# A change to a kernel

A Trainium2 kernel in raw Bass. Each change is traced through the code before it is run; then its result is given, and at the end why.

## The inputs

From the reference program:

~~~python
kernel_name = 'mk_macaron_d1_jaxref_r8_0da64a'
_drawn_inputs = setup_inputs
def setup_inputs(seed: int=0):
    np.random.seed(seed)
    _w = jnp.asarray
    def _L0_attn_setup():
        import jax, jax.numpy as jnp
        import numpy as np
        BATCH, SEQ, D_EMBED, N_HEADS, D_HEAD = (1, 256, 128, 16, 64)
        MASK_VAL = 10000000000.0
        key = jax.random.key(seed)
        ks = jax.random.split(key, 5)
        s = 1.0 / np.sqrt(D_EMBED).astype(np.float32)
        return {'x': jax.random.normal(ks[0], (BATCH, SEQ, D_EMBED), jnp.float32), 'W_Q': jax.random.normal(ks[1], (N_HEADS, D_HEAD, D_EMBED), jnp.float32) * s, 'W_K': jax.random.normal(ks[2], (N_HEADS, D_HEAD, D_EMBED), jnp.float32) * s, 'W_V': jax.random.normal(ks[3], (N_HEADS, D_HEAD, D_EMBED), jnp.float32) * s, 'W_O': jax.random.normal(ks[4], (N_HEADS, D_EMBED, D_HEAD), jnp.float32) * s}
    _L0_attn_in = _L0_attn_setup()
    def _L0_ffn_setup():
        import jax, jax.numpy as jnp
        import numpy as np
        NEG_INF = jnp.float32(-1000000000.0)
        def _router(x, Wr, br, top_k=2):
            logits = jnp.einsum('bsd,de->bse', x, Wr) + br
            _, top_idx = jax.lax.top_k(logits, top_k)
            num_experts = logits.shape[-1]
            mask = jnp.any(top_idx[..., None] == jnp.arange(num_experts), axis=-2)
            sparse_logits = jnp.where(mask, logits, NEG_INF)
            weights = jax.nn.softmax(sparse_logits, axis=-1)
            return (weights, top_idx, mask)
        key = jax.random.key(seed)
        ks = jax.random.split(key, 8)
        B, S, D, E, H = (4, 256, 128, 8, 512)
        sd = 1.0 / np.sqrt(D)
        sh = 1.0 / np.sqrt(H)
        x = jax.random.normal(ks[0], (B, S, D), dtype=jnp.float32)
        Wr = jax.random.normal(ks[1], (D, E), dtype=jnp.float32) * sd
        br = jnp.zeros((E,), dtype=jnp.float32)
        W1 = jax.random.normal(ks[2], (E, D, H), dtype=jnp.float32) * sd
        b1 = jnp.zeros((E, H), dtype=jnp.float32)
        W2 = jax.random.normal(ks[3], (E, H, D), dtype=jnp.float32) * sh
        b2 = jnp.zeros((E, D), dtype=jnp.float32)
        return {'x': x, 'Wr': Wr, 'br': br, 'W1': W1, 'b1': b1, 'W2': W2, 'b2': b2}
    _L0_ffn_in = _L0_ffn_setup()
    _d = {'L0_attn_x': _L0_attn_in['x'], 'L0_attn_W_Q': _L0_attn_in['W_Q'], 'L0_attn_W_K': _L0_attn_in['W_K'], 'L0_attn_W_V': _L0_attn_in['W_V'], 'L0_attn_W_O': _L0_attn_in['W_O'], 'L0_ffn_Wr': _L0_ffn_in['Wr'], 'L0_ffn_br': _L0_ffn_in['br'], 'L0_ffn_W1': _L0_ffn_in['W1'], 'L0_ffn_b1': _L0_ffn_in['b1'], 'L0_ffn_W2': _L0_ffn_in['W2'], 'L0_ffn_b2': _L0_ffn_in['b2']}
    _x0 = _d['L0_attn_x']
    _d['L0_attn_x'] = jax.random.normal(jax.random.fold_in(jax.random.key(seed), 1), (8, 512, 128), dtype=_x0.dtype)
    del _x0
    return _d
def setup_inputs(seed=0):
    import zlib
    import numpy as np
    out = dict(_drawn_inputs(seed))
    spreads = {'L0_ffn_br': (0.0, 0.1), 'L0_ffn_b1': (0.0, 0.1), 'L0_ffn_b2': (0.0, 0.1)}
    factors = {}
    for name, (base, spread) in spreads.items():
        noise = np.random.default_rng([zlib.crc32(name.encode()), seed]).standard_normal(out[name].shape)
        drawn = base * np.exp(spread * noise) if base else spread * noise
        out[name] = jnp.asarray(drawn.astype(out[name].dtype))
    for name, factor in factors.items():
        out[name] = (out[name] * factor).astype(out[name].dtype)
    return out
~~~

## The kernel

This version passes the check below. Parts that the changes do not touch are left out, as marked.

~~~python
import concourse.bass as bass
from concourse import mybir
from contextlib import ExitStack
def macaron_block_kernel(
    nc: bass.Bass,
    x: bass.AP,
    w_q: bass.AP,
    w_k: bass.AP,
    w_v: bass.AP,
    w_o: bass.AP,
    w_r: bass.AP,
    b_r: bass.AP,
# ... lines 13 to 17 left out
):
# ... lines 19 to 24 left out
    AX = mybir.AxisListType
    P = 128
    BATCH, SEQ, D = x.shape
    HEADS, DH, _ = w_q.shape
    TOKENS = BATCH * SEQ
    TILES = TOKENS // P
    QT = SEQ // P
    PAIRS = HEADS // 2
    STEPS = BATCH * PAIRS
    EXPERTS, _, HIDDEN = w_1.shape
    CHUNKS = HIDDEN // P
    TOP = 2
# ... lines 37 to 39 left out
    R = 2
    TS = R * P
    ROW = D + 16
    TOK, BEST, GATE1, STEP = range(D, D + 4)
# ... lines 44 to 46 left out
    UNITS = [(0, range(0, 1)), (0, range(1, 3)), (0, range(3, 5)), (0, range(5, BATCH)), *((1, range(b, b + 1)) for b in range(BATCH))]
    U1 = 4
    TABLES = [[(0, full_tiles(3), range(0, 3)), (full_tiles(3), full_tiles(5), range(3, 5)), (full_tiles(5), NT, range(5, BATCH))],
              [(0, full_tiles(6), range(0, 6)), (full_tiles(6), full_tiles(7), range(6, 7)), (full_tiles(7), NT, range(7, BATCH))]]
    TURNS = [(TABLES[0][2][0],), ()]
# ... lines 52 to 63 left out
    with ctx:
        def sb(name, shape, dt=fp32):
            return ctx.enter_context(nc.sbuf_tensor(name, shape, dt))
        def sem(name):
            return ctx.enter_context(nc.semaphore(name))
        ident = sb("ident", [P, P])
        causal = sb("causal", [P, SEQ])
        before_bf = sb("before_bf", [P, P], bf16)
        ones_bf = sb("ones_bf", [P, P], bf16)
        ones = sb("ones", [P, P])
# ... lines 74 to 79 left out
        wr_sb = sb("wr_sb", [D, EXPERTS])
        br_bc = sb("br_bc", [P, EXPERTS])
# ... lines 82 to 93 left out
        xs = sb("xs", [P, TILES, D])
        lot = Lots("arena", 11776)
        xr0 = lot(TILES * ROW).rearrange("p (t d) -> p t d", t=TILES)
# ... lines 97 to 100 left out
        P_COL = [0, P, 3 * P, 6 * P]
# ... lines 102 to 128 left out
        mean = sb("mean", [P, TILES])
        half_var = sb("half_var", [P, TILES])
        rstd = sb("rstd", [P, TILES])
        shift = sb("shift", [P, TILES])
# ... lines 133 to 152 stand in the diff
        place_f = sb("place_f", [P, 2])
        own = sb("own", [P, EXPERTS])
        own_row = sb("own_row", [P, EXPERTS])
# ... lines 156 to 190 left out
        x_slots = [nc.dram_tensor(f"x_slots{f}", [SPARE + TS, ROW], fp32).ap() for f in range(2)]
# ... lines 192 to 195 left out
        psum = ctx.enter_context(nc.psum_tensor("psum", [P, 8, 512], fp32))
        bank = [psum[:, i, :] for i in range(8)]
        x_loaded = [sem(f"x_loaded{u}") for u in range(U1)]
# ... lines 199 to 205 stand in the diff
        chain = sem("chain")
        norm_ready = sem("norm_ready")
        xr_ready = sem("xr_ready")
        xrt_ps = sem("xrt_ps")
        xt_taken = sem("xt_taken")
        logits_ps = sem("logits_ps")
        logits_taken = sem("logits_taken")
        delta_ready = sem("delta_ready")
        exp_delta = sem("exp_delta")
        counts_ready = sem("counts_ready")
        places_ps = sem("places_ps")
        places_taken = sem("places_taken")
        routed = sem("routed")
# ... lines 219 to 222 left out
        order_ps = sem("order_ps")
        hits_ready = sem("hits_ready")
        facts_ps = sem("facts_ps")
        tabled = sem("tabled")
# ... lines 227 to 235 left out
        up_ps = sem("up_ps")
# ... lines 237 to 258 left out
        s_ps = sem("s_ps")
# ... lines 260 to 271 left out
        def wait(engine, semaphore, value):
            if value > 0:
                engine.wait_ge(semaphore, value)
        S_USES, PT_USES, PT_ACT, PT_DVE, V_PAIRS = 3, 5, 3, 2, 4
        def number_of(engine, table, n, most_it_can_be):
            _, values = nc.values_load_multi_w_load_instructions(
# ... lines 278 to 286 left out
        def tables(f, t):
            return f * len(TABLES[0]) + t + 1
        def stored(n):
            return 16 * (n // YRING + 1)
        def last_in_place(j, tiles):
            return [n for n in range(tiles) if n % YRING == j][-1]
        def batch_rows(rows, b):
            return rows[b * SEQ:(b + 1) * SEQ, :].rearrange("(t p) d -> p t d", p=P)
# ... lines 295 to 300 stand in the diff
        SCATTERED = 16 * TOP * QT
        def pair_cols(i):
            return slice(i % PAIRS * P, (i % PAIRS + 1) * P)
        LONG, SHORT, SIDES = bank[0:2], bank[2:4], bank[4:6]
        RING_A, RING_B, RING_C, O_BANK = bank[4:8]
# ... lines 306 to 311 stand in the diff
            both = (SIDES, SIDES, SHORT, LONG)[t]
            col = 2 * P if t == 0 else 0
            return both[h][:, col:col + (t + 1) * P]
# ... lines 315 to 333 left out
        def _(sp):
            def blank_rows(f, row):
                rows = x_slots[f][bass.ds(row, TS), :].rearrange("(p r) d -> p (r d)", r=R)
# ... lines 337 to 349 left out
            def blank_ends(f, first, experts):
                _, values = nc.values_load_multi_w_load_instructions(
# ... lines 352 to 420 left out
                    fetch_results(n - FETCH_AT)
            for b in range(NT - FETCH_AT, BATCH):
                fetch_results(b)
# ... lines 424 to 435 stand in the diff
            for rows in (xr0, *xr1):
                pool.memset(rows[:, :, STEP + 1:ROW], 0.0)
# ... lines 438 to 447 stand in the diff
            for f in range(2):
# ... lines 449 to 457 stand in the diff
            pool.iota(behind[:, :, :], pattern=[[TS, NT], [1, R]], base=TOKENS, channel_multiplier=R,
                      allow_small_or_imprecise_dtypes=True).then_inc(const_ready, 1)
            pool.wait_ge(const_ready, 2)
            pool.tensor_scalar(behind[:, :, :], behind[:, :, :], 1.0 / TOKENS, None, ALU.mult)
            pool.tensor_scalar(slot_no[:, :], slot_no[:, :], 0.5, None, ALU.add)
            pool.affine_select(out=causal[:, SEQ - P:SEQ], in_=causal[:, SEQ - P:SEQ], compare_op=ALU.is_ge, fill=MASKED, base=0,
                               pattern=[[-1, P]], channel_multiplier=1).then_inc(const_ready, 1)
            def put(u, k, t, done):
                f = UNITS[u][0]
                at_tile = unit_tiles(u).start + t
                pool.indirect_dma_start(
                    out=x_slots[f][:, :], out_offset=bass.IndirectOffsetOnAxis(ap=slot[f][:, k, at_tile:at_tile + 1], axis=0),
                    in_=rows_of(u)[:, t, :], in_offset=None).then_inc(done, 16)
            def join(b):
                pool.wait_ge(ya_loaded[b % 2], SCATTERED * (b // 2 + 1))
                batch = xs[:, b * QT:(b + 1) * QT, :]
                pool.tensor_tensor(batch, batch, xa[b % 2], ALU.add).then_inc(first_added, 1)
                pool.wait_ge(first_added, b)
                pool.tensor_tensor(batch, batch, xc[b % 2], ALU.add).then_inc(joined, 1)
            def all_stored(tiles):
                for j in range(YRING):
                    pool.wait_ge(y_stored[j], stored(last_in_place(j, tiles)))
# ... lines 480 to 484 left out
            def put_results(n):
                pool.wait_ge(y_ready, NT + n + 1)
                for r in range(R):
# ... lines 488 to 528 stand in the diff
                all_stored(tiles)
                pool.wait_ge(found, b + 1)
                for t in range(QT):
                    if b == 0:
                        pool.wait_ge(up_ps, 2 * tiles + 3 + t * 3 // 2)
                    for k in range(TOP):
                        fetch(b, t, k, tiles)
            for i in range(STEPS):
# ... lines 537 to 540 left out
                if s < QT and b + 2 < BATCH:
                    if s == 0:
                        pool.wait_ge(xat_ps, b + 1)
                        wait(pool, joined, b + 1)
# ... lines 545 to 571 left out
        def _(act):
# ... lines 573 to 575 left out
            def normalise(g):
                for t in range(g * QT, (g + 1) * QT):
                    ins = act.activation(xr0[:, t, 0:D], xs[:, t, :], ACT.Identity, bias=shift[:, t:t + 1], scale=rstd[:, t:t + 1])
                ins.then_inc(xr_ready, 1)
            def take_rows(g, source):
                act.wait_ge(xrt_ps, g + 1)
                wait(act, logits_ps, g - 1)
                act.activation(xt[g % 2][:, :], source, ACT.Copy).then_inc(xt_taken, 1)
            def take_gates(u):
                act.wait_ge(delta_ready, u + 1)
                width = unit_tiles(u).stop - unit_tiles(u).start
                act.activation(e_delta[:, 0:width], delta[:, 0:width], ACT.Exp).then_inc(exp_delta, 1)
            def take_weights(n):
                act.wait_ge(wt_ps, n + 1)
                cols = slice(n % 2 * 512, (n % 2 + 1) * 512)
                dst = (wq_hi, wk_hi, wv_hi, wo_t)[n // 2]
                act.activation(dst[:, cols], WT_BANKS[n % 3], ACT.Copy, scale=SCALE if n < 2 else 1.0).then_inc(wt_hi_ready, 1)
# ... lines 593 to 692 left out
                high_x(1, 1)
                high_w(1, 2)
            def normalise_unit(u):
# ... lines 696 to 716 stand in the diff
            attention()
            experts(1)
            for b in range(BATCH):
                act.wait_ge(combined, b + 1)
                act.dma_start(batch_rows(out_rows, b), xs[:, b * QT:(b + 1) * QT, :]).then_inc(out_stored, 16)
        @block.vector
        def _(dve):
            chained = [0]
            def mark(ins):
                chained[0] += 1
                ins.then_inc(chain, 1)
                return chained[0]
            def after(step):
                dve.wait_ge(chain, step)
            def link(ins):
                after(mark(ins))
            def go_on(work, steps=1):
                for n, _ in enumerate(work):
                    if n + 1 == steps:
                        return
            def finish(work):
                for _ in work:
                    pass
# ... lines 740 to 788 left out
            def normalise(tokens, dst, col, ready):
                for n in range(tokens.shape[1]):
                    ins = dve.tensor_scalar(dst[:, n, 0:D], tokens[:, n, :], mean[:, col + n:col + n + 1],
                                            rstd[:, col + n:col + n + 1], ALU.subtract, ALU.mult)
                    if n % QT == QT - 1:
                        ins.then_inc(ready, 1)
                    yield
            def width(u):
                return unit_tiles(u).stop - unit_tiles(u).start
            def wide(per_token, u):
                return per_token.rearrange("p (t o) -> p t o", o=1).broadcast_to([P, width(u), EXPERTS])
            def per_expert(row, u):
# ... lines 801 to 841 stand in the diff
                rows = rows_of(u)
                ahead = next_row[f][:, :]
                dve.wait_ge(places_ps, u + 1)
# ... lines 845 to 847 left out
                dve.tensor_tensor(ahead, ahead, source[:, w * EXPERTS:(w + 1) * EXPERTS], ALU.add).then_inc(places_taken, 1)
                yield
                dve.wait_ge(places_taken, u + 1)
# ... lines 851 to 860 left out
                    after(step)
                both = [P, TOP, w, EXPERTS]
                step = mark(dve.tensor_tensor(at[:, :, 0:w, :], hot[:, :, 0:w, :],
# ... lines 864 to 886 stand in the diff
                step = mark(dve.tensor_tensor(own_row[:, :], own[:, :], ahead[:, :], ALU.mult))
                yield
                after(step)
                step = mark(dve.tensor_reduce(own_end[:, :], own_row[:, :], AX.X, ALU.add))
# ... lines 891 to 898 left out
                else:
# ... lines 900 to 903 left out
                    dve.tensor_scalar(key_diag[:, :], ident[:, :], key[:, 0:1], None, ALU.mult).then_inc(key_ready, 1)
# ... lines 905 to 919 left out
            def order_tiles(f, t, source):
                n0, n1, _ = TABLES[f][t]
# ... lines 922 to 939 left out
            def write_table(f, t, source):
                n0, n1, _ = TABLES[f][t]
# ... lines 942 to 986 left out
            def split_weights(n):
                cols = slice(n % 2 * 512, (n % 2 + 1) * 512)
                hi, lo = ((wq_hi, wq_lo), (wk_hi, wk_lo), (wv_hi, wv_lo))[n // 2]
                dve.wait_ge(wt_hi_ready, n + 1)
                dve.scalar_tensor_tensor(out=lo[:, cols], in0=WT_BANKS[n % 3], scalar=SCALE if n < 2 else 1.0,
                                         in1=hi[:, cols].bitcast(fp32), op0=ALU.mult, op1=ALU.subtract,
                                         ).then_inc(wt_lo_ready, 1)
# ... lines 994 to 1004 left out
            def take_row(f, n, work=()):
# ... lines 1006 to 1024 left out
                ins = dve.tensor_tensor(gate[n % 4][:, :], share[:, :], row[:, :, GATE1], ALU.add)
# ... lines 1026 to 1041 left out
            def take_y(f, n, work=()):
                c = f * NT + n
                dve.wait_ge(y_ps, c + 1)
                dve.wait_ge(chain, b2_done[f, n])
                for r in range(R):
                    if r > 0:
                        go_on(work)
                    ins = dve.scalar_tensor_tensor(out=y_sb[n % YRING][:, r, :], in0=Y_BANKS[n % 2][:, r * D:(r + 1) * D],
                                                   scalar=gate[n % 4][:, r:r + 1], in1=b2g[f][n % 4][:, r, :],
                                                   op0=ALU.mult, op1=ALU.add)
                ins.then_inc(y_ready, 1)
            def split_for_attention(b):
                dve.wait_ge(xn_hi_ready, b + 1)
                dve.tensor_tensor(xn_lo[b % 2][:, :], RING_A, xn_hi[b % 2][:, :].bitcast(fp32),
                                  ALU.subtract).then_inc(xn_lo_ready, 1)
            def experts(f):
# ... lines 1058 to 1064 left out
                for n in range(f, NT):
                    turning = n + 1 in TURNS[f]
                    pace = 3 if f == 0 and n >= NT - 5 else 1
                    combining = f == 1 and n >= COMBINE_AT
# ... lines 1069 to 1087 stand in the diff
                        finish(work)
                    if f == 0 and n == NT - 4:
                        work = first_norm()
                    if f == 1 and n == 2:
# ... lines 1092 to 1111 left out
                    if f == 1 and n == 14:
                        finish(write_table(1, 2, AUX[:, 2 * P:]))
                    if f == 1 and n == COMBINE_AT:
                        work = chain_of(combine(0), combine(1))
                    if turning:
# ... lines 1117 to 1139 stand in the diff
                        go_on(work, pace)
                    go_on(among)
                    if n + 2 < NT and n + 2 not in TURNS[f]:
                        low_w(f, n + 2)
# ... lines 1144 to 1149 left out
            def split_q(i):
                dve.wait_ge(q_hi_ready, i + 1)
                dve.tensor_tensor(q_lo[i % 2][:, :], Q_BANK, q_hi[i % 2][:, :].bitcast(fp32), ALU.subtract).then_inc(qk_lo_ready, 1)
            def split_k(i):
                dve.wait_ge(k_hi_ready, i + 1)
                dve.tensor_tensor(k_lo[i % 2][:, :], K_BANK, k_hi[i % 2][:, :].bitcast(fp32), ALU.subtract).then_inc(qk_lo_ready, 1)
# ... lines 1156 to 1189 left out
            def combine(b):
                for k in range(TOP):
                    dve.wait_ge(ye_loaded[b], 16 * TOP)
                    ins = dve.tensor_tensor(batch_of(b), batch_of(b), ye[b][k], ALU.add)
# ... lines 1194 to 1293 left out
            def unit_moments(u):
                cols = unit_tiles(u)
                yield from moments(cols)
                dve.scalar_tensor_tensor(out=shift[:, cols], in0=mean[:, cols], scalar=-1.0, in1=rstd[:, cols],
                                         op0=ALU.mult, op1=ALU.mult).then_inc(norm_ready, 1)
                yield
            def unit_measures(u):
                dve.wait_ge(x_loaded[u], 16)
                yield from measure(xs[:, unit_tiles(u), :], unit_tiles(u).start)
            def name_tiles():
                dve.tensor_scalar(its_expert[:, 0:1], number[:, :], EXPERTS - 1, None, ALU.bitwise_and)
                link(dve.tensor_scalar(its_expert[:, 1:2], number[:, :], 3, None, ALU.logical_shift_right))
                dve.tensor_copy(number_f[:, :], number[:, :])
                link(dve.tensor_copy(place_f[:, :], its_expert[:, :]))
                dve.tensor_scalar(own[:, :], own_row[:, :], place_f[:, 0:1], None, ALU.is_equal)
                dve.tensor_scalar(facts[:, 1:2], place_f[:, 0:1], -1.0, float(EXPERTS), ALU.mult, ALU.add)
                dve.tensor_scalar(begins[:, :], place_f[:, 0:1], float(REGION), None, ALU.mult)
# ... lines 1311 to 1342 stand in the diff
            experts(1)
            for b in range(2, BATCH):
                finish(combine(b))
# ... lines 1346 to 1361 stand in the diff
                wide = w * EXPERTS
                pe.matmul(dst[:, 0:wide], before_bf[:, :], count_bf[:, 0:wide], start=True, stop=False)
                for t in range(1, w):
                    pe.matmul(dst[:, t * EXPERTS:wide], ones_bf[:, :], count_bf[:, 0:wide - t * EXPERTS],
# ... lines 1366 to 1369 left out
                ins.then_inc(places_ps, 1)
            def spread_keys(t, dst):
                pe.wait_ge(key_ready, t + 1)
                pe.matmul(dst[:, 0:P], ones[:, :], key_diag[:, :], start=True, stop=True).then_inc(keys_ps, 1)
            def order_tiles(f, t, dst):
                pe.wait_ge(there_ready, tables(f, t))
                ahead, of = (later_bf[:, :], ones_bf[:, 0:1]) if f else (before_bf[:, :], there_bf[:, :])
                pe.matmul(dst[:, 0:1], ahead, of, start=True, stop=True).then_inc(order_ps, 1)
            def list_tiles(f, t, dst):
                pe.wait_ge(hits_ready, tables(f, t))
                pe.matmul(dst[:, 8:8 + 3 * NT], ones[:, :], hits[:, :, :].rearrange("p i n -> p (i n)"), start=True, stop=True).then_inc(facts_ps, 1)
            def prepare_bias():
                rows = EXPERTS * CHUNKS
                pe.transpose(bank[5][:, 0:rows], b1_nat, ident[0:rows, 0:rows]).then_inc(bias_ps, 1)
            def prepare_weights(n):
                pe.wait_ge(w_loaded, 64)
                wait(pe, wt_hi_ready, n - 2)
                wait(pe, wt_lo_ready, min(n - 2, 6))
                for a in range(4):
                    j = 4 * (n % 2) + a
                    rows = (wq_nat, wk_nat, wv_nat)[n // 2][:, j, :] if n < 6 else wo_nat[:, 2 * j:2 * j + 2, :].rearrange("e a h -> e (a h)")
                    ins = pe.transpose(WT_BANKS[n % 3][:, a * P:(a + 1) * P], rows, ident[:, :])
                ins.then_inc(wt_ps, 1)
# ... lines 1393 to 1426 left out
            def know(f, n):
                if starts_table(f, n):
                    pe.wait_ge(tabled, tables(f, table_of(f, n)))
# ... lines 1430 to 1435 left out
            def experts(f):
                if f == 0:
                    transpose_x(f, 0)
                    know(f, 0)
                for n in range(f, NT):
# ... lines 1441 to 1467 stand in the diff
                        list_tiles(1, 1, AUX[:, 2 * P:])
                    if f == 1 and n == 4:
                        pe.wait_ge(tabled, tables(1, 1))
                        transpose_rows(15, rows_of(U1 + 7), AUX)
                    if f == 1 and n == 5:
                        logits(15, AUX, 0)
                    if f == 1 and n == 8:
                        pe.wait_ge(logits_taken, U1 + 8)
# ... lines 1476 to 1493 left out
            def project_v(c, ring):
# ... lines 1495 to 1498 left out
                rows = slice(c % QT * P, (c % QT + 1) * P)
# ... lines 1500 to 1548 left out
            def attend(i):
# ... lines 1550 to 1552 left out
                for k in range(QT):
                    for h in range(2):
                        m = slice(h * DH, (h + 1) * DH)
                        col = i % V_PAIRS * P + h * DH
# ... lines 1557 to 1566 left out
            def attention():
# ... lines 1568 to 1619 left out
                transposes(STEPS - 1)
                project_out(STEPS - 2)
                spread_keys(1, AUX)
# ... lines 1623 to 1654 stand in the diff
            pe.wait_ge(w2_loaded, 32)
            experts(0)
            attention()
# ... lines 1658 to 1672 left out
    for i, (shape, dtype) in enumerate(_OUTS):
# ... lines 1674 to 1678 left out
~~~

## The check

Each version is built for the chip and then run in the instruction-level simulator with its race detector on. The run must end, and the outputs must be finite and agree with the reference within bounds. A version can fail by a data race, a semaphore race, a deadlock, NaN or inf, wrong values, a read of memory that it has not written, or a refusal by the build. The simulator fills memory that was never written with NaN and refuses most reads of bytes that still belong to an earlier tile.

## Change 1, to the kernel above

~~~diff
--- before.py
+++ after.py
@@ -133,20 +133,22 @@
         ln_t = sb("ln_t", [P, TILES])
         xt = [sb(f"xt{i}", [D, SEQ]) for i in range(2)]
         tok = sb("tok", [P, TILES], i32)
-        rank = sb("rank", [P, EXPERTS])
         WIDE = max(len(batches) for _, batches in UNITS) * QT
-        logit, cand, eq, place = (sb(n, [P, WIDE, EXPERTS]) for n in ("logit", "cand", "eq", "place"))
+        logit, raw, top, place = (sb(n, [P, WIDE, EXPERTS]) for n in ("logit", "raw", "top", "place"))
+        top_no = sb("top_no", [P, WIDE, EXPERTS], mybir.dt.uint32)
+        assert EXPERTS == 8
+        expert_no = sb("expert_no", [P, EXPERTS])
+        wr_centred = sb("wr_centred", [D, EXPERTS])
         hot = sb("hot", [P, TOP, WIDE, EXPERTS])
         at = sb("at", [P, TOP, WIDE, EXPERTS])
         count_bf = sb("count_bf", [P, WIDE * EXPERTS], bf16)
-        most, key2, delta, e_delta, gate0 = (sb(n, [P, WIDE]) for n in ("most", "key2", "delta", "e_delta", "gate0"))
-        at_row = sb("at_row", [P, TOP, WIDE])
+        delta, e_delta, gate0 = (sb(n, [P, WIDE]) for n in ("delta", "e_delta", "gate0"))
         slot = [sb(f"slot{f}", [P, TOP, TILES], i32) for f in range(2)]
         REGION = TOKENS + TS
         SPARE = EXPERTS * REGION
         assert TOKENS // TS * EXPERTS == P
         next_row = [sb(f"next_row{f}", [P, EXPERTS]) for f in range(2)]
-        reached = sb("reached", [P, EXPERTS])
+        reached = [sb(f"reached{t}", [P, EXPERTS]) for t in range(2)]
         tile_no = sb("tile_no", [P, NT])
         number = sb("number", [P, 1], i32)
         its_expert = sb("its_expert", [P, 2], i32)
@@ -199,7 +201,10 @@
         router_w_loaded = sem("router_w_loaded")
         w_loaded = sem("w_loaded")
         w2_loaded = sem("w2_loaded")
+        ident_zero, ident_ready = sem("ident_zero"), sem("ident_ready")
         const_ready = sem("const_ready")
+        numbered = sem("numbered")
+        centre_ps, centred = sem("centre_ps"), sem("centred")
         zeros_ready = sem("zeros_ready")
         wt_ps, wt_hi_ready, wt_lo_ready = sem("wt_ps"), sem("wt_hi_ready"), sem("wt_lo_ready")
         bias_ps, bias_ready = sem("bias_ps"), sem("bias_ready")
@@ -295,6 +300,8 @@
         def unit_tiles(u):
             batches = UNITS[u][1]
             return slice(batches[0] * QT, (batches[-1] + 1) * QT)
+        def first_unit(g):
+            return [g in batches for _, batches in UNITS[:U1]].index(True)
         def rows_of(u):
             f, batches = UNITS[u]
             return xr1[batches[0] % 2] if f else xr0[:, unit_tiles(u), :]
@@ -306,6 +313,7 @@
         Q_BANK, K_BANK = bank[2:4]
         XT_BANK, AUX = bank[2], bank[3]
         WT_BANKS = [bank[0], bank[1], bank[2]]
+        LOGIT_BANKS = [bank[5], bank[0], bank[1], bank[5]]
         H_BANKS = [(bank[0], bank[1]), (bank[4], bank[5])]
         Y_BANKS = [bank[6], bank[7]]
         def score_tile(t, h):
@@ -424,12 +432,18 @@
             sp.wait_ge(out_stored, 16 * BATCH)
         @block.gpsimd
         def _(pool):
+            pool.memset(ident[:, :], 0.0).then_inc(ident_zero, 1)
+            pool.memset(ones[:, :], 1.0)
+            pool.wait_ge(ident_zero, 1)
+            pool.affine_select(out=ident[:, :], in_=ident[:, :], compare_op=ALU.not_equal, fill=1.0, base=0,
+                               pattern=[[-1, P]], channel_multiplier=1).then_inc(ident_ready, 1)
+            pool.iota(number[:, :], pattern=[[0, 1]], base=0, channel_multiplier=1)
+            pool.iota(own_row[:, :], pattern=[[1, EXPERTS]], base=0, channel_multiplier=0,
+                      allow_small_or_imprecise_dtypes=True).then_inc(numbered, 1)
             pool.memset(blank[:, :], 0.0)
-            pool.memset(ident[:, :], 0.0)
             pool.memset(causal[:, :], 0.0)
             pool.memset(before_bf[:, :], 1.0)
             pool.memset(ones_bf[:, :], 1.0)
-            pool.memset(ones[:, :], 1.0)
             for f in range(2):
                 pool.memset(todo[f][:, :], 1.0)
             pool.memset(batches_ahead[:, :], 0.0)
@@ -438,10 +452,8 @@
             pool.memset(hits[:, :, :], 0.0).then_inc(const_ready, 1)
             pool.wait_ge(const_ready, 1)
             pool.memset(blank[:, :].rearrange("p (r d) -> p r d", r=R)[:, :, BEST], -1.0).then_inc(zeros_ready, 1)
-            pool.affine_select(out=ident[:, :], in_=ident[:, :], compare_op=ALU.not_equal, fill=1.0, base=0,
-                               pattern=[[-1, P]], channel_multiplier=1)
             pool.iota(tok[:, :], pattern=[[P, TILES]], base=0, channel_multiplier=1)
-            pool.iota(rank[:, :], pattern=[[-1, EXPERTS]], base=EXPERTS, channel_multiplier=0,
+            pool.iota(expert_no[:, :], pattern=[[1, EXPERTS]], base=0, channel_multiplier=0,
                       allow_small_or_imprecise_dtypes=True)
             pool.affine_select(out=before_bf[:, :], in_=before_bf[:, :], compare_op=ALU.is_gt, fill=0.0, base=0,
                                pattern=[[1, P]], channel_multiplier=-1)
@@ -449,9 +461,6 @@
                 pool.iota(next_row[f][:, :], pattern=[[REGION, EXPERTS]], base=0, channel_multiplier=0,
                           allow_small_or_imprecise_dtypes=True)
             pool.iota(slot_no[:, :], pattern=[[1, R]], base=0, channel_multiplier=R,
-                      allow_small_or_imprecise_dtypes=True)
-            pool.iota(number[:, :], pattern=[[0, 1]], base=0, channel_multiplier=1)
-            pool.iota(own_row[:, :], pattern=[[1, EXPERTS]], base=0, channel_multiplier=0,
                       allow_small_or_imprecise_dtypes=True)
             pool.iota(tile_no[:, :], pattern=[[1, NT]], base=0, channel_multiplier=0,
                       allow_small_or_imprecise_dtypes=True)
@@ -488,41 +497,13 @@
                     pool.indirect_dma_start(
                         out=y_rows[:, :], out_offset=bass.IndirectOffsetOnAxis(ap=y_tok[n % YRING][:, r:r + 1], axis=0),
                         in_=y_sb[n % YRING][:, r, :], in_offset=None).then_inc(y_put[n % YRING], 16)
-            def keep_beside(number_put):
-                if number_put == 10:
-                    pool.wait_ge(logits_ps, 4)
-                if number_put == 12:
-                    pool.wait_ge(logits_ps, 5)
-                if number_put == 14:
-                    pool.wait_ge(wt_ps, 3)
-                if number_put == 16:
-                    pool.wait_ge(order_ps, 1)
-                if number_put == 18:
-                    pool.wait_ge(xrt_ps, 6)
-                if number_put == 20:
-                    pool.wait_ge(xrt_ps, 7)
-                if number_put == 22:
-                    pool.wait_ge(places_ps, 3)
-                if number_put == 24:
-                    pool.wait_ge(logits_ps, 6)
-                if number_put == 26:
-                    pool.wait_ge(logits_ps, 7)
-                if number_put == 28:
-                    pool.wait_ge(wt_ps, 4)
-                if number_put == 30:
-                    pool.wait_ge(wt_ps, 5)
-                if number_put == 32:
-                    pool.wait_ge(wt_ps, 8)
-                if number_put in range(34, 48, 2):
-                    pool.wait_ge(up_ps, number_put // 2 - (16 if number_put < 40 else 15))
-                if number_put >= 48 and number_put % 2 == 0:
-                    pool.wait_ge(up_ps, 9 + (number_put - 48) * 5 // 7)
             for u in range(U1):
                 pool.wait_ge(routed, u + 1)
                 for t in range(unit_tiles(u).stop - unit_tiles(u).start):
+                    if t % QT == 0:
+                        pool.wait_ge(xr_ready, UNITS[u][1][t // QT] + 1)
                     for k in range(TOP):
                         number_put = TOP * (unit_tiles(u).start + t) + k
-                        keep_beside(number_put)
                         wait(pool, x_lane[number_put % UNDERWAY], 16 * (number_put // UNDERWAY))
                         put(u, k, t, x_lane[number_put % UNDERWAY])
             for b, tiles in ((0, FIRST_DONE), (1, NT)):
@@ -696,21 +677,32 @@
                 act.wait_ge(norm_ready, u + 1)
                 for g in UNITS[u][1]:
                     normalise(g)
+            def turned_rows(g):
+                take_rows(g, bank[6 + g % 2])
+            turned_rows(0)
             normalise_unit(0)
-            for u in range(U1):
-                for g in UNITS[u][1]:
-                    take_rows(g, bank[6 + g % 2])
-                if u == U1 - 2:
-                    for n in range(3):
-                        take_weights(n)
-                if u + 1 < U1:
-                    normalise_unit(u + 1)
-                    take_gates(u)
+            take_gates(0)
+            for g in range(1, 5):
+                turned_rows(g)
+            act.wait_ge(norm_ready, 2)
+            normalise(1)
+            take_gates(1)
+            turned_rows(5)
+            normalise(2)
+            turned_rows(6)
+            act.wait_ge(norm_ready, 3)
+            normalise(3)
+            take_gates(2)
+            turned_rows(7)
+            normalise(4)
+            for n in range(3):
+                take_weights(n)
+            normalise_unit(3)
+            take_gates(3)
             for n in range(3, 8):
                 take_weights(n)
             prepare_bias()
             high_w(0, 0)
-            take_gates(U1 - 1)
             high_x(0, 0)
             high_w(0, 1)
             experts(0)
@@ -801,41 +793,60 @@
                 return row.rearrange("p (o e) -> p o e", o=1).broadcast_to([P, width(u), EXPERTS])
             def take_logits(u, source):
                 w = width(u)
+                tiles = unit_tiles(u)
                 dve.wait_ge(logits_ps, (UNITS[u][1][-1] + 1) + BATCH * UNITS[u][0])
-                dve.tensor_tensor(logit[:, 0:w, :], source[:, 0:w * EXPERTS].rearrange("p (t e) -> p t e", e=EXPERTS),
-                                  per_expert(br_bc[:, :], u), ALU.add).then_inc(logits_taken, 1)
+                if UNITS[u][0] == 0:
+                    step = mark(dve.tensor_tensor(raw[:, 0:w, :], source[:, tiles.start * EXPERTS:tiles.stop * EXPERTS].rearrange("p (t e) -> p t e", e=EXPERTS),
+                                                  wide(rstd[:, tiles], u), ALU.mult))
+                    after(step)
+                    dve.tensor_tensor(logit[:, 0:w, :], raw[:, 0:w, :], per_expert(br_bc[:, :], u), ALU.add).then_inc(logits_taken, 1)
+                else:
+                    dve.tensor_tensor(logit[:, 0:w, :], source[:, 0:w * EXPERTS].rearrange("p (t e) -> p t e", e=EXPERTS),
+                                      per_expert(br_bc[:, :], u), ALU.add).then_inc(logits_taken, 1)
             def choose(u):
                 w = width(u)
                 rows = rows_of(u)
                 dve.wait_ge(logits_taken, u + 1)
-                def hottest(values, largest, best, hot_k):
-                    step = mark(dve.tensor_reduce(largest, values, AX.X, ALU.max))
+                for t in range(w):
+                    ins = dve.max(top[:, t, :], logit[:, t, :])
+                    if t + 1 == w:
+                        step = mark(ins)
                     yield
-                    after(step)
-                    step = mark(dve.tensor_tensor(eq[:, 0:w, :], values, wide(largest, u), ALU.is_equal))
+                after(step)
+                for t in range(w):
+                    ins = dve.max_index(top_no[:, t, :], top[:, t, :], logit[:, t, :])
+                    if t + 1 == w:
+                        step = mark(ins)
                     yield
-                    after(step)
-                    step = mark(dve.tensor_tensor(eq[:, 0:w, :], eq[:, 0:w, :], per_expert(rank[:, :], u), ALU.mult))
-                    yield
-                    after(step)
-                    step = mark(dve.tensor_reduce(best, eq[:, 0:w, :], AX.X, ALU.max))
-                    yield
-                    after(step)
-                    step = mark(dve.tensor_tensor(hot_k, per_expert(rank[:, :], u), wide(best, u), ALU.is_equal))
-                    yield
-                    after(step)
-                yield from hottest(logit[:, 0:w, :], most[:, 0:w], rows[:, :, BEST], hot[:, 0, 0:w, :])
-                step = mark(dve.scalar_tensor_tensor(out=cand[:, 0:w, :], in0=hot[:, 0, 0:w, :], scalar=-3e38, in1=logit[:, 0:w, :],
-                                                     op0=ALU.mult, op1=ALU.add))
-                yield
-                after(step)
-                yield from hottest(cand[:, 0:w, :], delta[:, 0:w], key2[:, 0:w], hot[:, 1, 0:w, :])
+                dve.tensor_tensor(delta[:, 0:w], top[:, 0:w, 1], top[:, 0:w, 0], ALU.subtract).then_inc(delta_ready, 1)
+                after(step)
+                both = [P, TOP, w, EXPERTS]
+                step = mark(dve.tensor_tensor(
+                    hot[:, :, 0:w, :], expert_no[:, :].rearrange("p (k t e) -> p k t e", k=1, t=1).broadcast_to(both),
+                    top_no[:, 0:w, 0:TOP].rearrange("p t (k o) -> p k t o", o=1).broadcast_to(both), ALU.is_equal))
+                yield
+                dve.tensor_scalar(rows[:, :, BEST], top_no[:, 0:w, 0], -1.0, float(EXPERTS), ALU.mult, ALU.add)
+                after(step)
                 dve.tensor_tensor(count_bf[:, 0:w * EXPERTS].rearrange("p (t e) -> p t e", e=EXPERTS), hot[:, 0, 0:w, :],
                                   hot[:, 1, 0:w, :], ALU.add).then_inc(counts_ready, 1)
-                dve.tensor_tensor(delta[:, 0:w], delta[:, 0:w], most[:, 0:w], ALU.subtract).then_inc(delta_ready, 1)
-                yield
                 dve.tensor_copy(rows[:, :, TOK].bitcast(i32), tok[:, unit_tiles(u)])
                 yield
+            def weigh(u):
+                w = width(u)
+                rows = rows_of(u)
+                dve.wait_ge(exp_delta, u + 1)
+                step = mark(dve.tensor_scalar(gate0[:, 0:w], e_delta[:, 0:w], 1.0, 2.0, ALU.add, ALU.mult))
+                yield
+                after(step)
+                step = mark(dve.reciprocal(gate0[:, 0:w], gate0[:, 0:w]))
+                yield
+                after(step)
+                step = mark(dve.tensor_tensor(rows[:, :, GATE1], gate0[:, 0:w], e_delta[:, 0:w], ALU.mult))
+                yield
+                after(step)
+                step = mark(dve.tensor_tensor(rows[:, :, STEP], gate0[:, 0:w], rows[:, :, GATE1], ALU.subtract))
+                yield
+                after(step)
             def place_rows(u, source):
                 f = UNITS[u][0]
                 w = width(u)
@@ -864,23 +875,10 @@
                                               place[:, 0:w, :].rearrange("p (o t) e -> p o t e", o=1).broadcast_to(both), ALU.mult))
                 yield
                 after(step)
-                step = mark(dve.tensor_reduce(at_row[:, :, 0:w], at[:, :, 0:w, :], AX.X, ALU.add))
-                yield
-                after(step)
-                dve.wait_ge(exp_delta, u + 1)
-                step = mark(dve.tensor_scalar(gate0[:, 0:w], e_delta[:, 0:w], 1.0, 2.0, ALU.add, ALU.mult))
-                yield
-                after(step)
-                step = mark(dve.reciprocal(gate0[:, 0:w], gate0[:, 0:w]))
-                yield
-                after(step)
-                step = mark(dve.tensor_tensor(rows[:, :, GATE1], gate0[:, 0:w], e_delta[:, 0:w], ALU.mult))
-                yield
-                after(step)
-                step = mark(dve.tensor_tensor(rows[:, :, STEP], gate0[:, 0:w], rows[:, :, GATE1], ALU.subtract))
-                yield
-                after(step)
-                dve.tensor_copy(slot[f][:, :, unit_tiles(u)], at_row[:, :, 0:w]).then_inc(routed, 1)
+                if f == 1:
+                    yield from weigh(u)
+                with nc.allow_low_precision(reason="whole numbers under 2 to the 24th, all but one of each sum zero"):
+                    dve.tensor_reduce(slot[f][:, :, unit_tiles(u)], at[:, :, 0:w, :], AX.X, ALU.add).then_inc(routed, 1)
                 yield
             def seek_tiles(f, t, ahead):
                 last = t == len(TABLES[f]) - 1
@@ -1069,19 +1067,12 @@
                     among = work if f == 1 and not combining else ()
                     if not combining:
                         go_on(work, pace)
-                    if f == 0 and n == 2:
-                        finish(order)
-                        finish(write_table(0, 1, AUX))
-                    elif n >= 2 and n not in TURNS[f]:
+                    if n >= 2 and n not in TURNS[f]:
                         take_y(f, n - 2, among)
                     if turning:
                         take_y(f, n - 1)
                     if not combining:
                         go_on(work, pace)
-                    if f == 0 and n == 4:
-                        finish(order_tiles(0, 2, AUX))
-                    if f == 0 and n == 5:
-                        finish(write_table(0, 2, AUX))
                     if f == 0 and n == 6:
                         work = find_all()
                     if f == 0 and n == NT - 5:
@@ -1117,23 +1108,11 @@
                         low_w(f, n + 1)
                     if n + 1 < NT:
                         low_x(f, n + 1)
-                        if f == 0 and n == 1:
-                            order = order_tiles(0, 1, AUX)
-                            go_on(order, 2)
-                        if f == 0 and n == 2:
-                            take_y(0, 0)
                         among = work if f == 1 and not combining else ()
                         go_on(among)
                         if f == 0 and n == 0:
-                            work = place_rows(U1 - 1, bank[4])
-                            go_on(work)
                             take_row(f, 0)
                         take_row(f, n + 1, among)
-                    if f == 0 and n == 0:
-                        finish(work)
-                        finish(seek_tiles(0, 1, reached[:, :]))
-                    if f == 0 and n == 2:
-                        finish(seek_tiles(0, 2, next_row[0]))
                     if combining:
                         go_on(work)
                     elif pace > 1:
@@ -1311,32 +1290,46 @@
                 link(dve.tensor_scalar(place_f[:, 1:2], place_f[:, 1:2], float(TS), None, ALU.mult))
                 link(dve.tensor_tensor(begins[:, :], begins[:, :], place_f[:, 1:2], ALU.add))
                 link(dve.tensor_scalar(facts[:, 0:1], begins[:, :], -float(SPARE), None, ALU.add))
-            for u in range(2):
-                finish(unit_measures(u))
-                finish(unit_moments(u))
+            def side_by_side(*works):
+                works = list(works)
+                while works:
+                    works = [work for work in works if next(work, works) is not works]
+            def table(t, ahead):
+                yield from seek_tiles(0, t, ahead)
+                yield from order_tiles(0, t, AUX)
+                yield from write_table(0, t, AUX)
+            dve.wait_ge(numbered, 1)
+            name_tiles()
             dve.wait_ge(router_w_loaded, 48)
+            dve.wait_ge(centre_ps, 1)
+            dve.scalar_tensor_tensor(out=wr_centred[:, :], in0=AUX[:, 2 * P:2 * P + EXPERTS], scalar=-1.0 / D, in1=wr_sb[:, :],
+                                     op0=ALU.mult, op1=ALU.add).then_inc(centred, 1)
+            finish(unit_measures(0))
+            finish(unit_moments(0))
             dve.wait_ge(const_ready, 2)
-            for u in range(U1):
-                take_logits(u, bank[5])
-                finish(choose(u))
-                if u + 2 < U1:
-                    finish(unit_measures(u + 2))
-                if u + 1 < U1:
-                    finish(place_rows(u, bank[4]))
-                if u + 2 < U1:
-                    finish(unit_moments(u + 2))
-                if u == 1:
-                    name_tiles()
-                    dve.wait_ge(const_ready, 3)
-                    finish(seek_tiles(0, 0, next_row[0]))
-                    finish(order_tiles(0, 0, bank[3]))
-                    finish(write_table(0, 0, bank[3]))
-                if u == 2:
-                    link(dve.tensor_copy(reached[:, :], next_row[0][:, :]))
-                    for n in range(3):
-                        split_weights(n)
+            def place_unit(u):
+                yield from choose(u)
+                yield from weigh(u)
+                yield from place_rows(u, bank[4])
+            take_logits(0, LOGIT_BANKS[0])
+            finish(place_unit(0))
+            finish(unit_measures(1))
+            side_by_side(unit_moments(1), unit_measures(2))
+            take_logits(1, LOGIT_BANKS[1])
+            side_by_side(place_unit(1), unit_moments(2))
+            link(dve.tensor_copy(reached[0][:, :], next_row[0][:, :]))
+            take_logits(2, LOGIT_BANKS[2])
+            side_by_side(place_unit(2), unit_measures(3))
+            link(dve.tensor_copy(reached[1][:, :], next_row[0][:, :]))
+            side_by_side(table(0, reached[0]), unit_moments(3))
+            take_logits(3, LOGIT_BANKS[3])
+            finish(place_unit(3))
+            for n in range(3):
+                split_weights(n)
             for n in range(3, 6):
                 split_weights(n)
+            finish(table(1, reached[1]))
+            finish(table(2, next_row[0]))
             dve.wait_ge(w2_loaded, 32)
             experts(0)
             attention()
@@ -1346,16 +1339,23 @@
         @block.tensor
         def _(pe):
             def transpose_rows(g, rows, dst):
-                pe.wait_ge(xr_ready, g + 1)
+                if g >= BATCH:
+                    pe.wait_ge(xr_ready, g + 1)
                 for t in range(QT):
                     ins = pe.transpose(dst[:, t * P:(t + 1) * P], rows[:, t, 0:D], ident[:, :])
                 ins.then_inc(xrt_ps, 1)
-            def logits(g, dst, col):
+            def logits(g, dst, col, weights=wr_sb):
                 pe.wait_ge(xt_taken, g + 1)
                 for t in range(QT):
                     to = col + t * EXPERTS
-                    ins = pe.matmul(dst[:, to:to + EXPERTS], xt[g % 2][:, t * P:(t + 1) * P], wr_sb[:, :], start=True, stop=True)
+                    ins = pe.matmul(dst[:, to:to + EXPERTS], xt[g % 2][:, t * P:(t + 1) * P], weights[:, :], start=True, stop=True)
                 ins.then_inc(logits_ps, 1)
+            def turn_tokens(g):
+                pe.wait_ge(x_loaded[first_unit(g)], 16)
+                wait(pe, xt_taken, g - 1)
+                transpose_rows(g, xs[:, g * QT:(g + 1) * QT, :], bank[6 + g % 2])
+            def first_logits(g):
+                logits(g, LOGIT_BANKS[first_unit(g)], g * QT * EXPERTS, wr_centred)
             def count(u, dst):
                 pe.wait_ge(counts_ready, u + 1)
                 w = unit_tiles(u).stop - unit_tiles(u).start
@@ -1441,27 +1441,17 @@
                     turning = n + 1 in TURNS[f]
                     if not turning and n + 1 < NT:
                         transpose_x(f, n + 1)
-                    if f == 0 and n == 1:
-                        pe.wait_ge(places_taken, U1)
                     up(f, n)
                     if f == 1 and n == 1:
                         project_out(STEPS - 1)
                     if f == 1 and n == 2:
                         pe.wait_ge(o_added, BATCH)
-                    if f == 0 and n == 2:
-                        list_tiles(0, 1, AUX)
                     if n >= 1:
                         down(f, n - 1)
                     if turning:
                         transpose_x(f, n + 1)
                     if n + 1 < NT:
                         know(f, n + 1)
-                    if f == 0 and n == 3:
-                        pe.wait_ge(tabled, tables(0, 1))
-                    if f == 0 and n in (1, 3):
-                        order_tiles(0, 1 + n // 2, AUX)
-                    if f == 0 and n == 4:
-                        list_tiles(0, 2, AUX)
                     if f == 1 and n == 1:
                         order_tiles(1, 1, AUX[:, P:])
                     if f == 1 and n == 2:
@@ -1623,32 +1613,50 @@
                 know(1, 1)
                 transpose_x(1, 1)
                 attend(STEPS - 1)
+            def place_unit(u):
+                wait(pe, places_taken, u)
+                count(u, bank[4])
+            def table(t):
+                order_tiles(0, t, AUX)
+                list_tiles(0, t, AUX)
+                pe.wait_ge(tabled, tables(0, t))
+            pe.wait_ge(ident_ready, 1)
+            pe.wait_ge(router_w_loaded, 48)
+            pe.matmul(AUX[:, 2 * P:2 * P + EXPERTS], ones[:, :], wr_sb[:, :], start=True, stop=True).then_inc(centre_ps, 1)
+            turn_tokens(0)
+            pe.wait_ge(centred, 1)
+            first_logits(0)
+            turn_tokens(1)
+            turn_tokens(2)
             pe.wait_ge(const_ready, 2)
-            pe.wait_ge(router_w_loaded, 48)
-            for u in range(U1):
-                batches = UNITS[u][1]
-                for n, g in enumerate(batches):
-                    wait(pe, xt_taken, g - 1)
-                    transpose_rows(g, xr0[:, g * QT:(g + 1) * QT, :], bank[6 + g % 2])
-                    if n == 0 and u > 0:
-                        pe.wait_ge(logits_taken, u)
-                    if n == (1 if u == U1 - 1 else 0) and u > 0:
-                        wait(pe, places_taken, u - 1)
-                        count(u - 1, bank[4])
-                    if n > 0:
-                        logits(g - 1, bank[5], (n - 1) * QT * EXPERTS)
-                logits(batches[-1], bank[5], (len(batches) - 1) * QT * EXPERTS)
-                if u == 2:
-                    for n in range(3):
-                        prepare_weights(n)
-                    order_tiles(0, 0, bank[3])
-                    list_tiles(0, 0, bank[3])
+            place_unit(0)
+            first_logits(1)
+            turn_tokens(3)
+            first_logits(2)
+            turn_tokens(4)
+            first_logits(3)
+            turn_tokens(5)
+            place_unit(1)
+            first_logits(4)
+            turn_tokens(6)
+            first_logits(5)
+            turn_tokens(7)
+            place_unit(2)
+            first_logits(6)
+            order_tiles(0, 0, AUX)
+            first_logits(7)
+            list_tiles(0, 0, AUX)
+            for n in range(3):
+                prepare_weights(n)
+            place_unit(3)
             for n in range(3, 8):
                 prepare_weights(n)
             pe.wait_ge(logits_taken, U1)
             prepare_bias()
-            pe.wait_ge(places_taken, U1 - 1)
-            count(U1 - 1, bank[4])
+            pe.wait_ge(tabled, tables(0, 0))
+            table(1)
+            table(2)
+            pe.wait_ge(places_taken, U1)
             pe.wait_ge(wt_hi_ready, 8)
             pe.wait_ge(wt_lo_ready, 6)
             pe.wait_ge(bias_ready, 1)
~~~

### Trace

1. Hunks in order.
   - Buffers: `rank`, `cand`, `eq`, `most`, `key2` and `at_row` go. `raw`, `top`, `top_no` (uint32), `expert_no`, `wr_centred` and two `reached` come.
   - Semaphores: `ident_zero`, `ident_ready`, `numbered`, `centre_ps` and `centred` are new.
   - `first_unit` and `LOGIT_BANKS` (banks 5, 0, 1, 5) are new.
   - Pool: `ident`, `ones`, `number` and `own_row` are made first. `keep_beside` goes, and `xr_ready` is waited on before puts.
   - Scalar: row copies, normalising, gates and weights are reordered.
   - Vector: router scaling by `rstd`, `max`/`max_index`, `weigh`, and an int32 reduce into `slot`. Tables 1 and 2 move ahead of `experts(0)`, and the wait for `const_ready` 3 goes.
   - Tensor: raw `xs` is transposed, the column sum goes to AUX, and a new order is used.

2. Does the router still compute the same number? Column sums of `wr_sb` come from `ones` times `wr_sb`. `scalar=-1.0 / D` then gives W minus its column mean, with D = 128. For raw x, x·(W − sumW/D) equals (x − mean)·W. The multiply by `rstd` and the add of `br_bc` finish it. Batch g writes columns from g*4*8. Unit 0 reads 0:32 of bank 5, unit 1 reads 32:96 of bank 0, unit 2 reads 96:160 of bank 1, and unit 3 reads 160:256 of bank 5. `take_logits` uses `tiles.start * EXPERTS` with starts 0, 4, 12, 20, so the columns agree. Units with f=1 keep normalised rows, default `wr_sb` and the old read.

3. Who writes the new operands first? `ident` memset raises `ident_zero`, Pool waits, and `affine_select` raises `ident_ready`. `ones` precedes that select on Pool's FIFO. `numbered` rises at `own_row`, after `number`, and DVE waits on it before `name_tiles`. `expert_no` and `tok` precede `const_ready` 2, which DVE awaits before choosing. `wr_centred` is covered by `centred`. `rstd` is complete before the matching `take_logits`, because `unit_moments`, unchanged from the passing version and run first, already needs it complete to form `shift`.

4. PSUM sharing. PE writes bank 5 for batch 5 after `place_unit(1)`, which needs `counts_ready` 2. That count follows the DVE read of unit 0's logits. `prepare_weights(0)` and `(1)` write banks 0 and 1 after `place_unit(2)`, so after the reads of units 1 and 2. Bank 4 is reused only after `places_taken` u. Banks 6 and 7 are guarded by `wait(pe, xt_taken, g - 1)`: batch 7 needs 6 copies, so batch 5's copy has left bank 7. `prepare_bias` writes bank 5 after `logits_taken` 4. AUX: `order_tiles` follows `there_ready`, later than the centring read, and each later table follows `tabled`. No bank is left open here.

5. Can the new order lock up at the start? ACT copies batch 0 (`xrt_ps` 1), normalises, then needs `delta_ready` 1. PE issued logits 0 after `xt_taken` 1, so DVE can choose. PE turns batches 1 and 2, counts unit 0, then needs `xt_taken` 2, which ACT gives after gate 0. Copy 3 needs `logits_ps` 2 and copy 4 needs 3. PE gives both before counting unit 1.

6. Middle and end. DVE unit 1 needs `exp_delta` 2, and ACT reaches it after copy 4 and `norm_ready` 2, already issued. Unit 2 needs `logits_ps` 5, given before turn 6. Its gate needs `norm_ready` 3, issued beside unit 1. PE lists table 0 after logits 7, which needs `xt_taken` 8. ACT's copy 7 needs `xrt_ps` 8 and `logits_ps` 6, both earlier. ACT then takes weights 0–2, which PE prepares after the listing. `norm_ready` 4 comes beside DVE's table 0, then gate 3. PE's `prepare_weights(3)` awaits the first split, which DVE runs after unit 3. PE's tables 1 and 2 come last on both sides. Every wait has its producer ahead.

7. Selection operands. `dve.max` gets 8 logits and gives 8 sorted values; `max_index` gives 8 uint32 numbers. `after(step)` stands between them, and again before `hot`. `hot` compares views broadcast to [128, 2, w, 8], three free dimensions like the existing `at` product. BEST is 8 − index, the former rank. `delta` is second minus first. Unit 3 has w = 12, equal to WIDE.

8. Does removing late processing lose an ordering of shared scratch? `weigh(u)` waits `exp_delta` u+1 and completes before the next choice. So ACT cannot overwrite `e_delta` early, as the next `delta_ready` follows that read. `count_bf` is rewritten only after DVE passed `places_ps` of the earlier unit. The slot reduction sums whole numbers with one nonzero, exact in fp32, inside `allow_low_precision`.

9. Puts without `keep_beside`. Those waits named PE progress only. Data in `xr0` columns 0:D is now guarded by `xr_ready` batch+1, raised in order 0 to 7. TOK, BEST, GATE1 and STEP are written before `routed`. `x_lane` still limits the number underway.

10. Table snapshots. Table 0 spans batches 0–2, and `reached[0]` is copied after unit 1. Table 1 spans 3–4, and `reached[1]` follows unit 2. Table 2 uses final `next_row`. While table 0 is interleaved with moments, unit 3 has not begun placing. The measure and moments bodies are left out, so shared scratch there cannot be judged.

11. The dropped `const_ready` 3. Pool scales `behind` and offsets `slot_no` after count 2, and masks `causal` last. Does DVE read `behind` or `slot_no` in the table functions? The printed parts of `seek_tiles` show `own`, `own_row`, `ahead` and `ident`, all covered. The remaining bodies are left out. Tile processing comes after rows that Pool itself scattered behind these instructions, which would order reads there. A direct read in `write_table` would be unordered, but no printed line makes one.

12. Forecast: the printed dependencies close. The riskiest new access is the reuse of bank 5 for unit 3's logits, closed by `counts_ready` 2. The residual danger is a hidden reader of `slot_no` or `behind`, which would show as a data race. A pass is more likely.

Verdict before the run: it passes the check (chance of passing: 66 in 100).

### Result

The version failed with a data race.

~~~text
RaceCondition: Single-core race (core 0)
READ(causal) without proper synchronization with prior op WRITE(causal) which is Pool instruction #33, but this READ is only synchronized with Pool instructions through #30.
Prior Instruction I-2134 :  PL TensorScalarAffineSelect out=[dt.float32@causal_set+384:[[512, 128], [1, 128]]] in=[R[Pool_val_-803929351_2135], dt.float32@causal_set+384:[[512, 128], [1, 128]]] base=0 pattern=[[-1, 128]] channel_multiplier=1 compare_op=AluOpType.is_ge fill_value=nan  update:S[const_ready]++1
Current Instruction I-9757 : DVE TENSOR_TENSOR_REDUCE_ADD_MIN wait:S[s_ps]>=1 out=[dt.float32@arena_set+768:[[11776, 128], [1, 512]], dt.float32@neg_max0_set+3:[[8, 128], [1, 1]]] in=[dt.float32@psum_set:[[4096, 128], [1, 512]], dt.float32@causal_set:[[512, 128], [1, 512]], 20000000000, -1] isa_opcode=174 verify=True op_name=TENSOR_TENSOR_REDUCE_ADD_MIN rd1_en=True subdim=0 shape=CustomDveShape.TTSS imm2=0.0 row=1 perf_max=0 stateful=False 
~~~

## Trying a fix

The prior write is Pool instruction #33, the `affine_select` that masks the last P columns of `causal` and raises `const_ready` to 3. The current one is the DVE reduce I-9757, which reads 512 columns of `causal`. Its own wait is `s_ps` at 1, and the Vector engine is ordered behind Pool only through #30. Counting back from #33, over the two `tensor_scalar` instructions on `slot_no` and `behind`, #30 is the `iota` that raises the count to 2. The change kept `dve.wait_ge(const_ready, 2)` but deleted `dve.wait_ge(const_ready, 3)` before the first `seek_tiles`. Step 11 weighed only `behind` and `slot_no`, not the mask. A repair can supply count 3 on the Vector engine before any such reader. Before table 0, its old place, it covers all three buffers.

~~~diff
--- before.py
+++ after.py
@@ -1322,4 +1322,5 @@
             side_by_side(place_unit(2), unit_measures(3))
             link(dve.tensor_copy(reached[1][:, :], next_row[0][:, :]))
+            dve.wait_ge(const_ready, 3)
             side_by_side(table(0, reached[0]), unit_moments(3))
             take_logits(3, LOGIT_BANKS[3])
~~~

Count 3 comes only from the mask's completion, so every later Vector read of `causal`, `behind` or `slot_no` follows #31 to #33. No lock-up arises: Pool reaches that `affine_select` after waits on `ident_zero` and on its own counts 1 and 2, before any wait on `routed`. No buffer or new semaphore is added. The remaining risk is a second fault in attention or the later phase that this race hid; a pass is more likely. Chance of passing: 86 in 100.

The patched version passed the check.

The pass confirms that the mask was the missing edge and that the early wait locks nothing up; the patched version was not run on a chip. It does not show whether the table functions read `behind` or `slot_no`. The patch cures the fault and keeps the rest of change 1. It gives up the freedom to begin table 0 before Pool's last setup write, as the kernel before the change also did.

## Why change 1 failed

The read of `causal` needs an ordering chain from the completion of Pool's select; this follows from the message and the code. Before the change that chain was the Vector engine's wait for count 3 under `if u == 1:`. The wait for `s_ps` does not replace it, because PE, which raises `s_ps`, has no printed wait on `const_ready` above 2.

On a chip, too, the Vector engine waits for no increment of the select before this read. The Trainium skill's overview says engines synchronise only through semaphores. The select is issued long before attention, so a stale mask is unlikely in practice; not run.

The trace in hindsight. Step 11 went wrong. It noted that Pool "masks `causal` last", then asked only "Does DVE read `behind` or `slot_no` in the table functions?" and did not ask who reads `causal`. It treated the wait as if it mattered only to readers of `behind` and `slot_no`.

The print showed enough to question the dropped wait. The third increment sits on the `causal` write, and the deleted line was the only printed wait for 3. A causal mask must be consumed in attention. The lines that read it are left out, so that the Vector engine is the reader is known from the message.

The same step claimed that later rows scattered by Pool "would order reads there". Step 9's DMAs are issued after the select, but their completion increments are not the select's. The Trainium skill's PSUM page says a sequencer waits only for earlier engine instructions to be dispatched. The message agrees: even in attention the Vector engine had no order behind the select.

The patched version waits before `table(0, reached[0])`, so the suspected gap on `behind` and `slot_no` is closed for all three tables, and its pass cannot tell whether there was one. Step 12 repeats the error of step 11: "the printed dependencies close" is false for `causal`, and the danger it named was not the reported one.

To carry over. When a rewrite drops a wait, list every write and every read that the awaited count covers and the remaining waits do not, and find another ordering chain from each write to each later reader or writer and from each read to each later writer of the same data, including those in phases the change does not touch. The chain may run through another engine's semaphore. A DMA issued later on the same queue is no proof that an earlier compute write has completed.
